# A change to a kernel

A Trainium2 kernel in Tile. Each change is traced through the code before it is run; then its result is given, and at the end why.

## The inputs

The reference program's inputs, by name, type and shape:

~~~text
x: float32 [6250, 256]
src: int32 [206250]
dst: int32 [206250]
L0_gnn_W: float32 [256, 256]
L0_gnn_att_src: float32 [4, 64]
L0_gnn_att_dst: float32 [4, 64]
L0_gnn_bias: float32 [256]
L0_ffn_ln_w: float32 [256]
L0_ffn_ln_b: float32 [256]
L0_ffn_W: float32 [256, 256]
L0_ffn_b: float32 [256]
~~~

## The kernel

This version passes the check below.

~~~python
from contextlib import ExitStack
import concourse.bass as bass
import concourse.tile as tile
from concourse import mybir
from concourse.bass import ds
F32 = mybir.dt.float32
BF16 = mybir.dt.bfloat16
I32 = mybir.dt.int32
AF = mybir.ActivationFunctionType
ALU = mybir.AluOpType
AX = mybir.AxisListType
PSUM = bass.MemoryType.PSUM
DRAM = bass.MemoryType.DRAM
P = 128
C = 256
NH = 4
HD = 64
HW = HD + 2
ROW = NH * HW
EPS = 1e-5
SLOPE = 0.2
N_ITERS = 30
SUBT = 7
GS = 4
GT = SUBT * GS
WIN = 32
BIG = 1e30
PAD_DST = 20000.0
LANES = 4
HEAD = [2, 2]
TAIL = [2, 2, 1]
STEPS = [1]
RS_C = 1.835255410905403e-20
def win_layout(ratio):
    return [max(0, min(WIN - 14, round((P * k + P / 2) / ratio + 0.5 - 7))) for k in range(SUBT)]
def gnn_ffn(tc, x, src, dst, gw, att_s, att_d, gbias, lnw, lnb, fw, fb, out):
    nc = tc.nc
    ctx = ExitStack()
    N = x.shape[0]
    E = src.shape[0]
    NT = -(-E // P)
    NSUB = -(-NT // SUBT)
    NG = -(-NSUB // GS)
    NB = -(-NG * GT // P)
    NTN = -(-N // P)
    n0s = [min(P * t, N - P) for t in range(NTN)]
    ratio = E / N
    CK = win_layout(ratio)
    WW = 14
    NPAD = N + WIN
    tiles_of = [list(range(SUBT * s, min(SUBT * s + SUBT, NT))) for s in range(NSUB)]
    cp = ctx.enter_context(tc.tile_pool(name="const", bufs=1))
    dp = ctx.enter_context(tc.tile_pool(name="dram", bufs=1, space=DRAM))
    tab = dp.tile([N, ROW], F32, name="tab")
    nd3 = dp.tile([NPAD, 24], BF16, name="nd3")
    par = [dp.tile([NPAD, ROW], F32, name=f"par{i}") for i in range(2)]
    smd = dp.tile([NB * P + 2, P], F32, name="smd")
    dld = dp.tile([NSUB, SUBT * P], BF16, name="dld")
    x1d = dp.tile([NTN, P, C], F32, name="x1d")
    ident = cp.tile([P, P], F32, name="ident")
    nc.gpsimd.memset(ident, 0.0)
    nc.gpsimd.affine_select(out=ident, in_=ident, pattern=[[-1, P]], compare_op=ALU.not_equal, fill=1.0, base=0, channel_multiplier=1)
    ones = cp.tile([P, P], F32, name="ones")
    nc.gpsimd.memset(ones, 1.0)
    inv = cp.tile([P, P], F32, name="inv")
    nc.gpsimd.memset(inv, 1.0 / C)
    ninv = cp.tile([P, P], F32, name="ninv")
    nc.gpsimd.memset(ninv, -1.0 / C)
    iow_i = cp.tile([P, WW], I32, name="iow_i")
    nc.gpsimd.iota(iow_i, pattern=[[1, WW]], base=0, channel_multiplier=0)
    iow = cp.tile([P, WW], BF16, name="iow")
    nc.vector.tensor_copy(iow, iow_i)
    iop_i = cp.tile([P, 1], I32, name="iop_i")
    nc.gpsimd.iota(iop_i, pattern=[[0, 1]], base=0, channel_multiplier=1)
    iop2 = cp.tile([P, 1], I32, name="iop2")
    nc.vector.tensor_scalar(iop2, iop_i, WIN - 1, None, ALU.bitwise_and)
    iop = cp.tile([P, 1], F32, name="iop")
    nc.vector.tensor_copy(iop, iop2)
    gb = cp.tile([P, C], F32, name="gb")
    nc.sync.dma_start(gb, gbias.rearrange("(o c) -> o c", o=1).to_broadcast([P, C]))
    srcT = cp.tile([P, NB * P], I32, name="srcT")
    loc = cp.tile([P, NSUB * SUBT], BF16, name="loc")
    d0i = cp.tile([1, NSUB], I32, name="d0i")
    wext = cp.tile([P, 2, ROW + NH], F32, name="wext")
    wq = cp.tile([P, 2, C], F32, name="wq")
    nd8 = cp.tile([P, NTN, 8], F32, name="nd8")
    flag_i = cp.tile([1, 1], I32, name="flag_i")
    def rsqrt(pool, ve, k, tag):
        w = pool.tile([P, k], F32, name=f"{tag}w", tag=f"{tag}w")
        a = pool.tile([P, k], F32, name=f"{tag}a", tag=f"{tag}a")
        nc.vector.tensor_scalar(w.bitcast(I32), ve.bitcast(I32), 1, 0x7FFFFFFF, ALU.logical_shift_right, ALU.bitwise_xor)
        nc.vector.tensor_scalar(w, w, RS_C, None, ALU.mult)
        for _ in range(3):
            nc.vector.tensor_tensor(a, w, w, ALU.mult)
            nc.vector.scalar_tensor_tensor(a, a, -0.5, ve, ALU.mult, ALU.mult)
            nc.vector.scalar_tensor_tensor(w, a, 1.5, w, ALU.add, ALU.mult)
        return w
    with tc.tile_pool(name="pro1", bufs=1) as p1, tc.tile_pool(name="pro2", bufs=2) as p2, \
            tc.tile_pool(name="props", bufs=2, space=PSUM) as pp:
        w0 = p1.tile([P, 2, C], F32, name="w0")
        nc.sync.dma_start(w0, gw.rearrange("(k p) c -> p k c", p=P))
        asb = p1.tile([P, C], F32, name="asb")
        nc.sync.dma_start(asb, att_s.rearrange("h f -> (h f)").rearrange("(o c) -> o c", o=1).to_broadcast([P, C]))
        adb = p1.tile([P, C], F32, name="adb")
        nc.sync.dma_start(adb, att_d.rearrange("h f -> (h f)").rearrange("(o c) -> o c", o=1).to_broadcast([P, C]))
        for k in range(2):
            v = wext[:, k, 0:ROW].rearrange("p (h w) -> p h w", w=HW)
            nc.vector.tensor_copy(v[:, :, 0:HD], w0[:, k, :].rearrange("p (h f) -> p h f", f=HD))
            nc.vector.memset(v[:, :, HD:HD + 1], 0.0)
            for b, o in ((asb, v[:, :, HD + 1:HW]), (adb, wext[:, k, ROW:ROW + NH].unsqueeze(2))):
                m = p2.tile([P, C], F32, name="wm")
                nc.vector.tensor_tensor(m, w0[:, k, :], b, ALU.mult)
                nc.vector.tensor_reduce(o, m.rearrange("p (h f) -> p h f", f=HD), AX.X, ALU.add)
        XB = 8
        for t0 in range(0, NTN, XB):
            ts_ = list(range(t0, min(t0 + XB, NTN)))
            xb = p2.tile([P, XB, C], F32, name="xb")
            full = [t for t in ts_ if P * (t + 1) <= N]
            if full:
                nc.sync.dma_start(xb[:, :len(full), :], x[P * full[0]:P * (full[-1] + 1), :].rearrange("(t p) c -> p t c", p=P))
            if len(full) < len(ts_):
                nc.sync.dma_start(xb[:, len(full), :], x[N - P:N, :])
            st = p2.tile([P, XB, 6], F32, name="st")
            mv = p2.tile([P, XB, 2], F32, name="mv")
            for j in range(len(ts_)):
                nc.vector.bn_stats(st[:, j, :], xb[:, j, :])
                nc.vector.bn_aggr(mv[:, j, :], st[:, j, :])
            k = len(ts_)
            ve = p2.tile([P, XB], F32, name="ve")
            nc.vector.tensor_scalar(ve[:, :k], mv[:, :k, 1], EPS, None, ALU.add)
            r = rsqrt(p2, ve[:, :k], k, "pr")
            for j, t in enumerate(ts_):
                g = p2.tile([P, C], F32, name="g")
                nc.vector.tensor_scalar(g, xb[:, j, :], mv[:, j, 0:1], r[:, j:j + 1], ALU.subtract, ALU.mult)
                gt_ps = pp.tile([P, 2, P], F32, name="gt_ps")
                for c in range(2):
                    nc.tensor.transpose(gt_ps[:, c, :], g[:, c * P:(c + 1) * P], ident)
                gt = p2.tile([P, 2, P], F32, name="gt")
                nc.scalar.copy(gt, gt_ps)
                h_ps = pp.tile([P, ROW + NH], F32, name="h_ps")
                for c in range(2):
                    nc.tensor.matmul(h_ps, gt[:, c, :], wext[:, c, :], start=(c == 0), stop=(c == 1))
                ht = p2.tile([P, ROW], F32, name="ht")
                nc.scalar.copy(ht, h_ps[:, 0:ROW])
                hv = ht.rearrange("p (h w) -> p h w", w=HW)
                nc.gpsimd.memset(hv[:, :, HD:HD + 1], 1.0)
                nc.vector.tensor_copy(nd8[:, t, 0:NH], h_ps[:, ROW:ROW + NH])
                nc.vector.tensor_copy(nd8[:, t, NH:8], hv[:, :, HD + 1])
                nc.sync.dma_start(tab[n0s[t]:n0s[t] + P, :], ht)
        nb3 = p1.tile([P, NTN, 3, 8], BF16, name="nb3")
        rem = p1.tile([P, NTN, 8], F32, name="rem")
        nc.vector.tensor_copy(nb3[:, :, 0, :], nd8)
        nc.vector.tensor_tensor(rem, nd8, nb3[:, :, 0, :], ALU.subtract)
        nc.vector.tensor_copy(nb3[:, :, 1, :], rem)
        nc.vector.tensor_tensor(rem, rem, nb3[:, :, 1, :], ALU.subtract)
        nc.vector.tensor_copy(nb3[:, :, 2, :], rem)
        nf = N // P
        nc.sync.dma_start(nd3[0:nf * P, :].rearrange("(t p) v -> p t v", p=P), nb3[:, :nf, :, :].rearrange("p t a v -> p t (a v)"))
        if nf < NTN:
            o = nf * P - (N - P)
            nc.sync.dma_start(nd3[nf * P:N, :], nb3[o:P, nf, :, :].rearrange("p a v -> p (a v)"))
        zb = p1.tile([P, 24], BF16, name="zb")
        nc.vector.memset(zb, 0.0)
        nc.sync.dma_start(nd3[N:NPAD, :], zb[0:WIN, :])
        zt = p1.tile([P, 4 * ROW], F32, name="zt")
        nc.gpsimd.memset(zt, 0.0)
        for d in par:
            q = NPAD // (4 * P)
            for i in range(q):
                nc.sync.dma_start(d[4 * P * i:4 * P * (i + 1), :].rearrange("(p k) r -> p (k r)", p=P), zt)
            for a in range(4 * P * q, NPAD, P):
                b = min(a + P, NPAD)
                nc.sync.dma_start(d[a:b, :], zt[0:b - a, 0:ROW])
        fwn = p1.tile([P, 2, C], F32, name="fwn")
        nc.sync.dma_start(fwn, fw.rearrange("(k p) c -> p k c", p=P))
        lnc = p1.tile([P, 2, 2], F32, name="lnc")
        nc.sync.dma_start(lnc[:, 0, :], lnw.rearrange("(k p) -> p k", p=P))
        nc.sync.dma_start(lnc[:, 1, :], lnb.rearrange("(k p) -> p k", p=P))
        fbr = p1.tile([1, C], F32, name="fbr")
        nc.sync.dma_start(fbr, fb.rearrange("(o c) -> o c", o=1))
        wt = p1.tile([P, 2, C], F32, name="wt")
        for kc in range(2):
            wt_ps = pp.tile([P, C], F32, name="wt_ps")
            for kd in range(2):
                nc.tensor.transpose(wt_ps[:, kd * P:(kd + 1) * P], fwn[:, kd, kc * P:(kc + 1) * P], ident)
            nc.vector.tensor_copy(wt[:, kc, :], wt_ps)
            nc.vector.tensor_scalar(wq[:, kc, :], wt[:, kc, :], lnc[:, 0, kc:kc + 1], None, ALU.mult)
        kb_ps = pp.tile([P, C], F32, name="wt_ps")
        for kc in range(2):
            lbb = p2.tile([P, P], F32, name="lbb")
            nc.vector.tensor_scalar(lbb, inv, lnc[:, 1, kc:kc + 1], None, ALU.mult)
            nc.tensor.matmul(kb_ps, lbb, wt[:, kc, :], start=(kc == 0), stop=False)
            nc.tensor.matmul(kb_ps, ninv, wq[:, kc, :], start=False, stop=False)
        nc.tensor.matmul(kb_ps, inv[0:1, :], fbr, start=False, stop=True)
        for kc in range(2):
            nc.vector.tensor_tensor(wq[:, kc, :], wq[:, kc, :], kb_ps, ALU.add)
        def load_rows(a, pad, nm):
            r_i = p1.tile([P, NB, P], I32, name=f"{nm}_i")
            nfb = E // (P * P)
            nc.gpsimd.memset(r_i[:, nfb:NB, :], int(pad))
            if nfb:
                nc.sync.dma_start(r_i[:, :nfb, :], a[0:nfb * P * P].rearrange("(b p j) -> p b j", p=P, j=P))
            rest = E - nfb * P * P
            fr = rest // P
            if fr:
                nc.sync.dma_start(r_i[0:fr, nfb, :], a[nfb * P * P:nfb * P * P + fr * P].rearrange("(p j) -> p j", j=P))
            if rest % P:
                nc.sync.dma_start(r_i[fr:fr + 1, nfb, 0:rest % P], a[nfb * P * P + fr * P:E].rearrange("(o j) -> o j", o=1))
            r_f = p1.tile([P, NB, P], F32, name=f"{nm}_f")
            nc.vector.tensor_copy(r_f, r_i)
            return r_f
        sf = load_rows(src, 0, "src")
        df = load_rows(dst, PAD_DST, "dst")
        dstT = p1.tile([P, NB * P], F32, name="dstT")
        for b in range(NB):
            for f, o in ((sf, srcT), (df, dstT)):
                tp = pp.tile([P, P], F32, name="gt_ps")
                nc.tensor.transpose(tp, f[:, b, :], ident)
                nc.vector.tensor_copy(o[:, b * P:(b + 1) * P], tp)
        d0f = p1.tile([1, NSUB], F32, name="d0f")
        nc.vector.tensor_copy(d0f, dstT[0:1, 0:NSUB * SUBT].rearrange("o (s k) -> o s k", k=SUBT)[:, :, 0])
        nc.vector.tensor_copy(d0i, d0f)
        d0_ps = pp.tile([P, NSUB], F32, name="h_ps")
        nc.tensor.matmul(d0_ps, ones[0:1, :], d0f, start=True, stop=True)
        d0b = p1.tile([P, NSUB], F32, name="d0b")
        nc.scalar.copy(d0b, d0_ps)
        lv = loc.rearrange("p (s k) -> p s k", k=SUBT)
        dv = dstT[:, 0:NSUB * SUBT].rearrange("p (s k) -> p s k", k=SUBT)
        for k in range(SUBT):
            nc.vector.scalar_tensor_tensor(lv[:, :, k], dv[:, :, k], float(-CK[k]), d0b, ALU.add, ALU.subtract)
        rowb = p1.tile([1, NB * P + 1], F32, name="rowb")
        nc.vector.memset(rowb[:, 0:1], -1.0)
        nc.sync.dma_start(rowb[:, 1:NB * P + 1], dstT[P - 1:P, :])
        l1 = p1.tile([P, NB, 1], F32, name="l1")
        l1_ps = pp.tile([P, NB], F32, name="h_ps")
        for b in range(NB):
            nc.tensor.matmul(l1_ps[:, b:b + 1], rowb[0:1, b * P:(b + 1) * P], ones[0:1, 0:1], start=True, stop=True)
        nc.vector.tensor_copy(l1[:, :, 0], l1_ps)
        sm = p1.tile([P, NB, P], F32, name="sm")
        nc.vector.tensor_tensor(sm[:, :, 1:P], df[:, :, 1:P], df[:, :, 0:P - 1], ALU.is_equal)
        nc.vector.tensor_tensor(sm[:, :, 0:1], df[:, :, 0:1], l1, ALU.is_equal)
        nc.vector.tensor_scalar(sm, sm, 2 * BIG, -BIG, ALU.mult, ALU.add)
        nc.sync.dma_start(smd[1:NB * P + 1, :].rearrange("(b p) j -> p b j", p=P), sm)
        edge = p1.tile([1, P], F32, name="edge")
        nc.vector.memset(edge, -BIG)
        nc.sync.dma_start(smd[0:1, :], edge)
        nc.sync.dma_start(smd[NB * P + 1:NB * P + 2, :], edge)
        for s0 in range(0, NSUB, P):
            s1 = min(s0 + P, NSUB)
            dl_i = p2.tile([P, SUBT * P], I32, name="dl_i")
            fl = min(s1, E // (SUBT * P))
            if fl < s1:
                nc.gpsimd.memset(dl_i, int(PAD_DST))
            if fl > s0:
                nc.sync.dma_start(dl_i[0:fl - s0, :], dst[s0 * SUBT * P:fl * SUBT * P].rearrange("(p j) -> p j", j=SUBT * P))
            if fl < s1:
                nc.sync.dma_start(dl_i[fl - s0:fl - s0 + 1, 0:E - fl * SUBT * P], dst[fl * SUBT * P:E].rearrange("(o j) -> o j", o=1))
            dl_f = p2.tile([P, SUBT * P], F32, name="dl_f")
            nc.vector.tensor_copy(dl_f[:s1 - s0], dl_i[:s1 - s0])
            dl_b = p2.tile([P, SUBT * P], BF16, name="dl_b")
            nc.vector.tensor_scalar(dl_b[:s1 - s0], dl_f[:s1 - s0], dl_f[:s1 - s0, 0:1], None, ALU.subtract)
            nc.sync.dma_start(dld[s0:s1, :], dl_b[:s1 - s0])
        slack = p1.tile([P, 8], F32, name="slack")
        nc.vector.memset(slack, 1.0)
        dif = p1.tile([P, NB, P - 1], F32, name="dif")
        nc.vector.tensor_tensor(dif, df[:, :, 1:P], df[:, :, 0:P - 1], ALU.subtract)
        nc.vector.tensor_reduce(slack[:, 0:1], dif, AX.XY, ALU.min)
        row = p1.tile([1, NB * P], F32, name="row")
        nc.vector.tensor_tensor(row, dstT[0:1, :], rowb[:, 0:NB * P], ALU.subtract)
        nc.vector.tensor_reduce(slack[0:1, 1:2], row, AX.X, ALU.min)
        nc.vector.tensor_tensor(row[:, 1:NT], dstT[0:1, 1:NT], rowb[:, 0:NT - 1], ALU.subtract)
        nc.vector.tensor_reduce(slack[0:1, 2:3], row[:, 1:NT], AX.X, ALU.min)
        nc.vector.tensor_scalar(slack[0:1, 2:3], slack[0:1, 2:3], -1.0, None, ALU.add)
        mm = p1.tile([P, 4], F32, name="mm")
        nc.vector.memset(mm, 0.0)
        lastp = E - (NT - 1) * P
        nc.vector.tensor_reduce(mm[:, 0:1], loc[:, 0:NT - 1], AX.X, ALU.min)
        nc.vector.tensor_reduce(mm[:, 1:2], loc[:, 0:NT - 1], AX.X, ALU.max)
        nc.vector.tensor_copy(mm[0:lastp, 2:3], loc[0:lastp, NT - 1:NT])
        nc.vector.tensor_copy(slack[:, 3:4], mm[:, 0:1])
        nc.vector.tensor_scalar(slack[:, 4:5], mm[:, 1:2], -1.0, float(WW - 1), ALU.mult, ALU.add)
        nc.vector.tensor_scalar(mm[:, 3:4], mm[:, 2:3], -1.0, float(WW - 1), ALU.mult, ALU.add)
        nc.vector.tensor_tensor(slack[:, 5:6], mm[:, 2:3], mm[:, 3:4], ALU.min)
        nc.vector.tensor_tensor(row[:, 0:NSUB - 2], d0f[:, 2:NSUB], d0f[:, 0:NSUB - 2], ALU.subtract)
        nc.vector.tensor_reduce(slack[0:1, 6:7], row[:, 0:NSUB - 2], AX.X, ALU.min)
        nc.vector.tensor_scalar(slack[0:1, 6:7], slack[0:1, 6:7], float(-WIN), None, ALU.add)
        lin_i = p1.tile([1, NSUB], I32, name="lin_i")
        nc.gpsimd.iota(lin_i, pattern=[[1, NSUB]], base=-2, channel_multiplier=0)
        nc.vector.tensor_copy(row[:, 0:NSUB], lin_i)
        nc.vector.scalar_tensor_tensor(row[:, 0:NSUB], row[:, 0:NSUB], -SUBT * P / ratio, d0f, ALU.mult, ALU.add)
        nc.vector.tensor_reduce(slack[0:1, 7:8], row[:, 0:NSUB], AX.X, ALU.min)
        smin = p1.tile([P, 1], F32, name="smin")
        nc.vector.tensor_reduce(smin, slack, AX.X, ALU.min)
        nc.vector.tensor_scalar(smin, smin, 0.0, None, ALU.is_lt)
        fl_ps = pp.tile([1, 1], F32, name="h_ps")
        nc.tensor.matmul(fl_ps, ones[:, 0:1], smin, start=True, stop=True)
        nc.vector.tensor_copy(flag_i, fl_ps)
    behind = [min(NSUB, int(P * (t + 1) * ratio / (SUBT * P)) + 3) for t in range(NTN)]
    def natural(pool, rows, z0, x1):
        pe = pool.tile([P, ROW], F32, name="pe")
        po = pool.tile([P, ROW], F32, name="po")
        hn = pool.tile([P, ROW], F32, name="hn")
        xt = pool.tile([P, C], F32, name="xt")
        nc.sync.dma_start(pe, par[0][rows, :])
        nc.sync.dma_start(po, par[1][rows, :])
        nc.sync.dma_start(hn, tab[rows, :])
        nc.sync.dma_start(xt, x[rows, :])
        nc.vector.tensor_tensor(pe, pe, po, ALU.add)
        pv = pe.rearrange("p (h w) -> p h w", w=HW)
        hv = hn.rearrange("p (h w) -> p h w", w=HW)
        q = pool.tile([P, 4, NH], F32, name="q")
        den, num = pv[:, :, HD], pv[:, :, HD + 1]
        nc.vector.tensor_scalar(q[:, 0, :], den, 1e-30, None, ALU.max)
        nc.vector.reciprocal(q[:, 0, :], q[:, 0, :])
        nc.vector.tensor_scalar(q[:, 1, :], den, 1e-30, None, ALU.is_lt)
        nc.vector.tensor_tensor(q[:, 0, :], q[:, 0, :], num, ALU.mult)
        nc.vector.tensor_tensor(q[:, 0, :], q[:, 0, :], q[:, 1, :], ALU.max)
        nc.vector.tensor_tensor(q[:, 2, :], den, q[:, 0, :], ALU.add)
        nc.vector.reciprocal(q[:, 2, :], q[:, 2, :])
        av = po[:, 0:C].rearrange("p (h f) -> p h f", f=HD)
        nc.vector.tensor_tensor(av, hv[:, :, 0:HD], q[:, 0, :].unsqueeze(2).to_broadcast([P, NH, HD]), ALU.mult)
        nc.vector.tensor_tensor(av, av, pv[:, :, 0:HD], ALU.add)
        nc.vector.tensor_tensor(av, av, q[:, 2, :].unsqueeze(2).to_broadcast([P, NH, HD]), ALU.mult)
        nc.vector.tensor_tensor(po[:, 0:C], po[:, 0:C], gb, ALU.add)
        nc.vector.scalar_tensor_tensor(x1, po[:, 0:C], 0.0, xt, ALU.max, ALU.add)
        st = pool.tile([P, 6], F32, name="nst")
        mv = pool.tile([P, 2], F32, name="nmv")
        nc.vector.bn_stats(st, x1)
        nc.vector.bn_aggr(mv, st)
        ve = pool.tile([P, 1], F32, name="nve")
        nc.vector.tensor_scalar(ve, mv[:, 1:2], EPS, None, ALU.add)
        r = rsqrt(pool, ve, 1, "nr")
        nc.vector.tensor_scalar(z0, x1, mv[:, 0:1], r, ALU.subtract, ALU.mult)
    def ffn_front(lane, w, z):
        pool, ln = lane
        s = pool.tile([P, w, C], F32, name="s", tag=f"s{ln}")
        st = pool.tile([P, w, 6], F32, name="fst", tag=f"st{ln}")
        mv = pool.tile([P, w, 2], F32, name="fmv", tag=f"mv{ln}")
        for a in range(0, w, 2):
            b, zh = min(a + 2, w), z[a // 2]
            nc.scalar.activation(s[:, a:b, :], zh, AF.Tanh)
            nc.vector.scalar_tensor_tensor(s[:, a:b, :], s[:, a:b, :], 0.01, zh, ALU.mult, ALU.add)
            nc.scalar.activation(s[:, a:b, :], s[:, a:b, :], AF.Silu)
            for j in range(a, b):
                nc.vector.bn_stats(st[:, j, :], s[:, j, :])
                nc.vector.bn_aggr(mv[:, j, :], st[:, j, :])
        ve = pool.tile([P, w], F32, name="fve", tag=f"ve{ln}")
        nc.vector.tensor_scalar(ve, mv[:, :, 1], EPS, None, ALU.add)
        r = rsqrt(pool, ve, w, f"fr{ln}")
        cc = pool.tile([P, w], F32, name="fcc", tag=f"cc{ln}")
        nc.vector.tensor_tensor(cc, mv[:, :, 0], r, ALU.mult)
        nc.vector.tensor_scalar(cc, cc, -1.0, 1.0, ALU.mult, ALU.add)
        return s, r, cc
    def ffn_back(lane, psum, w, s, r, cc):
        pool, ln = lane
        outs = []
        for a in range(0, w, 2):
            n = min(2, w - a)
            tp = psum.tile([P, 2, 2, P], F32, name="tp")
            for j in range(a, a + n):
                nc.scalar.activation(s[:, j, :], s[:, j, :], AF.Identity, scale=r[:, j:j + 1], bias=cc[:, j:j + 1])
                for c in range(2):
                    nc.tensor.transpose(tp[:, c, j - a, :], s[:, j, c * P:(c + 1) * P], ident)
            gt = pool.tile([P, 2, 2, P], F32, name="fgt", tag=f"gt{ln}_{a}")
            nc.scalar.copy(gt[:, :, :n, :], tp[:, :, :n, :])
            zp = psum.tile([P, 2, C], F32, name="zp")
            for j in range(n):
                for c in range(2):
                    nc.tensor.matmul(zp[:, j, :], gt[:, c, j, :], wq[:, c, :], start=(c == 0), stop=(c == 1))
            outs.append(zp[:, :n, :])
        return outs
    def fast():
        with ExitStack() as fx:
            pool = lambda nm, bufs, **kw: fx.enter_context(tc.tile_pool(name=nm, bufs=bufs, **kw))
            hp = pool("hp", 3)
            g1 = pool("g1", 1)
            g2 = pool("g2", 2)
            np_ = pool("np", 2)
            fp = pool("fp", 1)
            ps_f = pool("ps_f", 2, space=PSUM)
            ps_a = pool("ps_a", 2, space=PSUM)
            ps_m = pool("ps_m", 2, space=PSUM)
            sws = []
            for i in range(2):
                sw = g1.tile([P, GT, NH, WIN], F32, name=f"sw{i}")
                nc.gpsimd.memset(sw, 0.0)
                sws.append(sw)
            zrow = g1.tile([1, ROW], BF16, name="zrow")
            nc.vector.memset(zrow, 0.0)
            groups = []
            for g in range(NG):
                groups.append([t for t in range(GT * g, min(GT * g + GT, NT))])
            hs, As = {}, {}
            ad_last, st_last = [], []
            def queued(last, f, *args):
                if len(last) >= 8:
                    with tc.issue_after(last[-8].ins):
                        last.append(f(*args))
                else:
                    last.append(f(*args))
            def gather(g):
                h = hp.tile([P, GT, ROW], F32, name="h")
                for i, t in enumerate(groups[g]):
                    nc.gpsimd.indirect_dma_start(out=h[:, i, :], out_offset=None, in_=tab[:, :], in_offset=bass.IndirectOffsetOnAxis(ap=srcT[:, t:t + 1], axis=0))
                hs[g] = h
            def attend(g):
                tl = groups[g]
                nt = len(tl)
                subs = [s for s in range(GS * g, min(GS * g + GS, NSUB))]
                ns = len(subs)
                h = hs[g]
                hv = h.rearrange("p t (h w) -> p h t w", w=HW)
                ad = g2.tile([P, 24], BF16, name="ad")
                dl = g2.tile([P, SUBT * P], BF16, name="dl")
                def load_ad(q, s):
                    v = nc.sync.value_load(d0i[0:1, s:s + 1], min_val=0, max_val=N - 1)
                    return nc.sync.dma_start(ad[WIN * q:WIN * (q + 1), :], nd3[ds(v, WIN), :])
                for q, s in enumerate(subs):
                    queued(ad_last, load_ad, q, s)
                    nc.sync.dma_start(dl[WIN * q:WIN * (q + 1), :], dld[s:s + 1, :].to_broadcast([WIN, SUBT * P]))
                ot = g2.tile([P, SUBT * P], BF16, name="ot")
                nc.vector.tensor_scalar(ot[:WIN * ns], dl[:WIN * ns], iop[:WIN * ns], None, ALU.is_equal)
                a = g2.tile([P, NH, GT + 2], F32, name="a")
                As[g] = a
                if nt < GT or g == NG - 1:
                    nc.vector.memset(a, 0.0)
                if g == 0:
                    nc.vector.memset(a[:, :, 0:1], 0.0)
                else:
                    nc.vector.tensor_copy(a[:, :, 0], As[g - 1][:, :, GT])
                nc.vector.tensor_copy(a[:, :, 1:1 + nt], hv[:, :, :nt, HD + 1])
                if g + 1 < NG:
                    nc.vector.tensor_copy(a[:, :, GT + 1], hs[g + 1].rearrange("p t (h w) -> p h t w", w=HW)[:, :, 0, HD + 1])
                yield
                sm_g = g2.tile([P, 3 * P + 1], F32, name="sm_g")
                r0 = GT * g
                for hh in range(NH):
                    base = smd[r0:r0 + GT, :]
                    nc.sync.dma_start(sm_g[GT * hh:GT * (hh + 1), :], bass.AP(tensor=base.tensor, offset=base.offset, ap=[[P, GT], [1, 3 * P + 1]]))
                R = NH * GT
                at = ps_m.tile([P, 3, P], F32, name="m")
                for i in range(3):
                    ac = g2.tile([P, NH, GT], F32, name="ac")
                    nc.vector.tensor_copy(ac, a[:, :, i:i + GT])
                    nc.tensor.transpose(at[:R, i, :], ac.rearrange("p h t -> p (h t)"), ident)
                yield
                fw_ = g1.tile([P, 2 * P], F32, name="fw_")
                bw_ = g1.tile([P, 2 * P], F32, name="bw_")
                nc.vector.tensor_tensor_scan(fw_[:R, :], sm_g[:R, 0:2 * P], at[:R, 0:2, :].rearrange("p a b -> p (a b)"), -BIG, ALU.min, ALU.max)
                nc.vector.tensor_tensor_scan(bw_[:R, :][:, ::-1], sm_g[:R, P + 1:3 * P + 1][:, ::-1], at[:R, 1:3, :].rearrange("p a b -> p (a b)")[:, ::-1], -BIG, ALU.min, ALU.max)
                mx_r = g1.tile([P, P], F32, name="mx_r")
                nc.vector.tensor_tensor(mx_r[:R, :], fw_[:R, P:2 * P], bw_[:R, 0:P], ALU.max)
                mt = ps_m.tile([P, NH, GT], F32, name="m")
                nc.tensor.transpose(mt.rearrange("p h t -> p (h t)"), mx_r[:R, :], ident[:R, :R])
                yield
                e8 = g2.tile([P, 8, GT], F32, name="e8")
                for q, s in enumerate(subs):
                    k = len(tiles_of[s])
                    ep = ps_m.tile([P, SUBT, 3, 8], F32, name="m")
                    for j in range(k):
                        nc.tensor.matmul(ep[:, j, :, :].rearrange("p a v -> p (a v)"), ot[WIN * q:WIN * (q + 1), P * j:P * (j + 1)], ad[WIN * q:WIN * (q + 1), :], start=True, stop=True, tile_position=(WIN * q, 0))
                    nc.vector.tensor_reduce(e8[:, :, SUBT * q:SUBT * q + k].rearrange("p v t -> p t v"), ep[:, :k, :, :].rearrange("p t a v -> p t v a"), AX.X, ALU.add)
                yield
                z = g2.tile([P, 3, NH, GT], F32, name="z")
                zz = z[:, :, :, :nt]
                own, adst = e8[:, NH:8, :nt], e8[:, 0:NH, :nt]
                nc.vector.tensor_tensor(zz[:, 0], a[:, :, 1:1 + nt], adst, ALU.add)
                nc.vector.tensor_tensor(zz[:, 1], own, adst, ALU.add)
                nc.vector.tensor_tensor(zz[:, 2], mt[:, :, :nt], own, ALU.max)
                nc.vector.tensor_tensor(zz[:, 2], zz[:, 2], adst, ALU.add)
                for i in range(3):
                    nc.vector.scalar_tensor_tensor(zz[:, i], zz[:, i], SLOPE, zz[:, i], ALU.mult, ALU.max)
                yield
                wt_ = g2.tile([P, NH, GT], F32, name="wt_")
                for i in range(2):
                    nc.vector.tensor_tensor(zz[:, i], zz[:, i], zz[:, 2], ALU.subtract)
                nc.scalar.activation(wt_[:, :, :nt], zz[:, 0], AF.Exp)
                nc.scalar.activation(hv[:, :, :nt, HD + 1], zz[:, 1], AF.Exp)
                yield
                oh = g1.tile([P, GT, WW], F32, name="oh")
                nc.vector.tensor_tensor(oh[:, :nt, :], loc[:, tl[0]:tl[0] + nt].unsqueeze(2).to_broadcast([P, nt, WW]), iow.unsqueeze(1).to_broadcast([P, nt, WW]), ALU.is_equal)
                sw = sws[g % 2]
                swq = sw.rearrange("p (q k) h w -> p q k h w", k=SUBT)
                ohq = oh.rearrange("p (q k) w -> p q k w", k=SUBT)
                wq_ = wt_.rearrange("p h (q k) -> p q k h", k=SUBT)
                for k in range(SUBT):
                    n = sum(1 for s in subs if len(tiles_of[s]) > k)
                    if n:
                        nc.vector.tensor_tensor(swq[:, :n, k, :, CK[k]:CK[k] + WW], ohq[:, :n, k, :].unsqueeze(2).to_broadcast([P, n, NH, WW]), wq_[:, :n, k, :].unsqueeze(3).to_broadcast([P, n, NH, WW]), ALU.mult)
                agg = ps_a.tile([P, ROW], F32, name="agg")
                nc.tensor.matmul(agg, zrow[:, 0:P], zrow, start=True, stop=False)
                for k in range(SUBT):
                    yield
                    for hh in range(NH):
                        for q, s in enumerate(subs):
                            kk = len(tiles_of[s])
                            if k < kk:
                                nc.tensor.matmul(agg[WIN * q:WIN * (q + 1), HW * hh:HW * (hh + 1)], sw[:, SUBT * q + k, hh, :], h[:, SUBT * q + k, HW * hh:HW * (hh + 1)], start=False, stop=(k == kk - 1 and hh == NH - 1), tile_position=(0, WIN * q))
                yield
                pg = g2.tile([P, ROW], F32, name="pg")
                nc.scalar.copy(pg[:WIN * ns], agg[:WIN * ns])
                def store(q, s):
                    v = nc.sync.value_load(d0i[0:1, s:s + 1], min_val=0, max_val=N - 1)
                    return nc.sync.dma_start(par[s % 2][ds(v, WIN), :], pg[WIN * q:WIN * (q + 1), :])
                for q, s in enumerate(subs):
                    queued(st_last, store, q, s)
            sizes = []
            left = NTN - sum(HEAD) - sum(TAIL)
            sizes = HEAD + [4] * (left // 4) + ([left % 4] if left % 4 else []) + TAIL if left > 0 else [1] * NTN
            units = []
            for n in sizes:
                a0 = units[-1][-1] + 1 if units else 0
                units.append(list(range(a0, a0 + n)))
            ready = [max(behind[t] - 1 for t in u) // GS for u in units]
            def finish(u, ln):
                ts_ = units[u]
                w = len(ts_)
                z0 = fp.tile([P, w, C], F32, name="z0", tag=f"z0{ln}")
                for j, t in enumerate(ts_):
                    x1 = np_.tile([P, C], F32, name="x1")
                    natural(np_, slice(n0s[t], n0s[t] + P), z0[:, j, :], x1)
                    nc.sync.dma_start(x1d[t], x1)
                    yield
                z = [z0[:, i:min(i + 2, w), :] for i in range(0, w, 2)]
                for it in range(N_ITERS):
                    f = ffn_front((fp, ln), w, z)
                    yield
                    z = ffn_back((fp, ln), ps_f, w, *f)
                    if it + 1 < N_ITERS:
                        yield
                for j, t in enumerate(ts_):
                    x1 = np_.tile([P, C], F32, name="xr")
                    nc.sync.dma_start(x1, x1d[t])
                    nc.vector.tensor_tensor(x1, x1, z[j // 2][:, j % 2, :], ALU.add)
                    o = P * t - n0s[t]
                    nc.sync.dma_start(out[P * t:n0s[t] + P, :], x1[o:, :])
                yield
            lanes = [None] * LANES
            waiting = []
            turn = [0]
            def ffn_step():
                for i in range(LANES):
                    if lanes[i] is None and waiting:
                        lanes[i] = finish(waiting.pop(0), i)
                for _ in range(LANES):
                    i = turn[0]
                    turn[0] = (i + 1) % LANES
                    if lanes[i] is not None:
                        try:
                            next(lanes[i])
                        except StopIteration:
                            lanes[i] = None
                            return ffn_step()
                        return True
                return False
            gather(0)
            nu = 0
            for g in range(NG):
                if g + 1 < NG:
                    gather(g + 1)
                parts = attend(g)
                n = 0
                for _ in parts:
                    for _ in range(STEPS[n % len(STEPS)]):
                        ffn_step()
                    n += 1
                while nu < len(units) and ready[nu] <= g:
                    waiting.append(nu)
                    nu += 1
            while ffn_step():
                pass
    def slow():
        with ExitStack() as fx:
            pool = lambda nm, bufs, **kw: fx.enter_context(tc.tile_pool(name=nm, bufs=bufs, **kw))
            g1 = pool("s1", 1)
            g2 = pool("s2", 2)
            sd = pool("sd", 1, space=DRAM)
            ps_f = pool("ps_f", 2, space=PSUM)
            ps_s = pool("ps_s", 2, space=PSUM)
            mxd = sd.tile([NPAD, NH], F32, name="mxd")
            ndf = sd.tile([NPAD, 8], F32, name="ndf")
            for t in range(NTN):
                o = P * t - n0s[t]
                nc.sync.dma_start(ndf[P * t:n0s[t] + P, :], nd8[o:P, t, :])
                nc.sync.dma_start(mxd[P * t:n0s[t] + P, :], nd8[o:P, t, NH:8])
            z8 = g1.tile([P, 8], F32, name="z8")
            nc.vector.memset(z8, 0.0)
            nc.sync.dma_start(ndf[N:NPAD, :], z8[0:WIN, :])
            nc.sync.dma_start(mxd[N:NPAD, :], z8[0:WIN, 0:NH])
            def edges(e0, n):
                si = g2.tile([P, 1], I32, name="si")
                di = g2.tile([P, 1], I32, name="di")
                if n < P:
                    nc.vector.memset(si, 0)
                    nc.vector.memset(di, N)
                nc.sync.dma_start(si[:n], src[ds(e0, n)].rearrange("(p o) -> p o", o=1))
                nc.sync.dma_start(di[:n], dst[ds(e0, n)].rearrange("(p o) -> p o", o=1))
                dfl = g2.tile([P, 1], F32, name="dfl")
                nc.vector.tensor_copy(dfl, di)
                dfb = g2.tile([P, P], F32, name="dfb")
                nc.vector.tensor_copy(dfb, dfl.to_broadcast([P, P]))
                dp_ = ps_s.tile([P, P], F32, name="sp")
                nc.tensor.transpose(dp_, dfb, ident)
                eq = g2.tile([P, P], F32, name="eq")
                nc.vector.tensor_scalar(eq, dp_, dfl, None, ALU.is_equal)
                h = g2.tile([P, ROW], F32, name="sh")
                nc.gpsimd.indirect_dma_start(out=h, out_offset=None, in_=tab[:, :], in_offset=bass.IndirectOffsetOnAxis(ap=si, axis=0))
                mg = g2.tile([P, NH], F32, name="mg")
                nc.gpsimd.indirect_dma_start(out=mg, out_offset=None, in_=mxd[:, :], in_offset=bass.IndirectOffsetOnAxis(ap=di, axis=0))
                return di, eq, h, h.rearrange("p (h w) -> p h w", w=HW), mg
            def maxima(e0, n):
                di, eq, h, hv, mg = edges(e0, n)
                nc.vector.tensor_scalar(eq, eq, BIG, -BIG, ALU.mult, ALU.add)
                for hh in range(NH):
                    ab = g2.tile([P, P], F32, name="ab")
                    nc.vector.tensor_copy(ab, hv[:, hh, HD + 1:HW].to_broadcast([P, P]))
                    ap_ = ps_s.tile([P, P], F32, name="sp")
                    nc.tensor.transpose(ap_, ab, ident)
                    nc.vector.tensor_tensor(ab, ap_, eq, ALU.add)
                    mh = g2.tile([P, 1], F32, name="mh")
                    nc.vector.tensor_reduce(mh, ab, AX.X, ALU.max)
                    nc.vector.tensor_tensor(mg[:, hh:hh + 1], mg[:, hh:hh + 1], mh, ALU.max)
                nc.gpsimd.indirect_dma_start(out=mxd[:, :], out_offset=bass.IndirectOffsetOnAxis(ap=di, axis=0), in_=mg, in_offset=None)
            def sums(e0, n):
                di, eq, h, hv, mg = edges(e0, n)
                v = g2.tile([P, 8], F32, name="v")
                nc.gpsimd.indirect_dma_start(out=v, out_offset=None, in_=ndf[:, :], in_offset=bass.IndirectOffsetOnAxis(ap=di, axis=0))
                cur = g2.tile([P, ROW], F32, name="cur")
                nc.gpsimd.indirect_dma_start(out=cur, out_offset=None, in_=par[0][:, :], in_offset=bass.IndirectOffsetOnAxis(ap=di, axis=0))
                z = g2.tile([P, 3, NH], F32, name="sz")
                nc.vector.tensor_tensor(z[:, 0], hv[:, :, HD + 1], v[:, 0:NH], ALU.add)
                nc.vector.tensor_tensor(z[:, 1], v[:, NH:8], v[:, 0:NH], ALU.add)
                nc.vector.tensor_tensor(z[:, 2], mg, v[:, 0:NH], ALU.add)
                nc.vector.scalar_tensor_tensor(z, z, SLOPE, z, ALU.mult, ALU.max)
                for i in range(2):
                    nc.vector.tensor_tensor(z[:, i], z[:, i], z[:, 2], ALU.subtract)
                wu = g2.tile([P, 2, NH], F32, name="wu")
                nc.scalar.activation(wu, z[:, 0:2], AF.Exp)
                nc.vector.tensor_copy(hv[:, :, HD + 1], wu[:, 1])
                nc.vector.tensor_tensor(hv, hv, wu[:, 0].unsqueeze(2).to_broadcast([P, NH, HW]), ALU.mult)
                sp = ps_s.tile([P, ROW], F32, name="sp")
                nc.tensor.matmul(sp, eq, h, start=True, stop=True)
                nc.vector.tensor_tensor(cur, cur, sp, ALU.add)
                nc.gpsimd.indirect_dma_start(out=par[0][:, :], out_offset=bass.IndirectOffsetOnAxis(ap=di, axis=0), in_=cur, in_offset=None)
            for step in (maxima, sums):
                with tc.For_i(0, E // P, 1) as i:
                    step(i * P, P)
                if E % P:
                    step(E // P * P, E % P)
            def nodes(n0, first):
                z0 = g2.tile([P, C], F32, name="sz0")
                x1 = g2.tile([P, C], F32, name="sx1")
                natural(g2, ds(n0, P), z0, x1)
                z = [z0.unsqueeze(1)]
                for _ in range(N_ITERS):
                    z = ffn_back((g2, 0), ps_f, 1, *ffn_front((g2, 0), 1, z))
                nc.vector.tensor_tensor(x1, x1, z[0][:, 0, :], ALU.add)
                nc.sync.dma_start(out[ds(n0 + first, P - first), :], x1[first:, :])
            with tc.For_i(0, N // P, 1) as i:
                nodes(i * P, 0)
            if N % P:
                nodes(N - P, P - N % P)
    flag = nc.values_load(flag_i[0:1, 0:1], min_val=0, max_val=P)
    with tc.If(flag < 1) as cmp:
        fast()
    with cmp.Else():
        slow()
    ctx.close()
_INS = ['x', 'src', 'dst', 'L0_gnn_W', 'L0_gnn_att_src', 'L0_gnn_att_dst', 'L0_gnn_bias', 'L0_ffn_ln_w', 'L0_ffn_ln_b', 'L0_ffn_W', 'L0_ffn_b']
_OUTS = [((6250, 256), 'float32')]
def kernel(**inputs):
    import numpy as _np
    import concourse.bacc as _bacc
    import concourse.tile as _tile
    from concourse import mybir as _mybir
    from concourse.bass_utils import run_bass_kernel_spmd as _run
    nc = _bacc.Bacc("TRN2", target_bir_lowering=False, num_devices=1)
    arrays, args = {}, []
    for name in _INS:
        a = _np.ascontiguousarray(inputs[name])
        arrays[f"in_{name}_dram"] = a
        args.append(nc.dram_tensor(f"in_{name}_dram", a.shape, _mybir.dt.from_np(a.dtype), kind="ExternalInput").ap())
    for i, (shape, dtype) in enumerate(_OUTS):
        dt = _mybir.dt.from_np(_np.dtype(dtype))
        args.append(nc.dram_tensor(f"out_{i}_dram", shape, dt, kind="ExternalOutput").ap())
    with _tile.TileContext(nc) as tc:
        gnn_ffn(tc, *args)
    r = _run(nc, [arrays], core_ids=[0])
    got = tuple(r.results[0][f"out_{i}_dram"] for i in range(len(_OUTS)))
    return got[0]
~~~

## The check

Each version is built for the chip and then run in the instruction-level simulator with its race detector on. The run must end, and the outputs must be finite and agree with the reference within bounds. A version can fail by a data race, a semaphore race, a deadlock, NaN or inf, wrong values, a read of memory that it has not written, or a refusal by the build. The simulator fills memory that was never written with NaN and refuses most reads of bytes that still belong to an earlier tile. Tile gives a tile its slot at its first write; tiles of one tag take their slots in the order in which the code first writes them, while other ready work may be reordered; a deadlock over slots is found when the kernel is built.

## Change 1, to the kernel above

~~~diff
--- before.py
+++ after.py
@@ -26,7 +26,7 @@
 WIN = 32
 BIG = 1e30
 PAD_DST = 20000.0
-LANES = 4
+LANES = 3
 HEAD = [2, 2]
 TAIL = [2, 2, 1]
 STEPS = [1]
@@ -356,14 +356,14 @@
         outs = []
         for a in range(0, w, 2):
             n = min(2, w - a)
-            tp = psum.tile([P, 2, 2, P], F32, name="tp")
+            tp = psum.tile([P, 2, 2, P], F32, name="tp", tag=f"ps{ln}_{a}")
             for j in range(a, a + n):
                 nc.scalar.activation(s[:, j, :], s[:, j, :], AF.Identity, scale=r[:, j:j + 1], bias=cc[:, j:j + 1])
                 for c in range(2):
                     nc.tensor.transpose(tp[:, c, j - a, :], s[:, j, c * P:(c + 1) * P], ident)
             gt = pool.tile([P, 2, 2, P], F32, name="fgt", tag=f"gt{ln}_{a}")
             nc.scalar.copy(gt[:, :, :n, :], tp[:, :, :n, :])
-            zp = psum.tile([P, 2, C], F32, name="zp")
+            zp = psum.tile([P, 2, C], F32, name="zp", tag=f"ps{ln}_{a}")
             for j in range(n):
                 for c in range(2):
                     nc.tensor.matmul(zp[:, j, :], gt[:, c, j, :], wq[:, c, :], start=(c == 0), stop=(c == 1))
@@ -377,9 +377,9 @@
             g2 = pool("g2", 2)
             np_ = pool("np", 2)
             fp = pool("fp", 1)
-            ps_f = pool("ps_f", 2, space=PSUM)
-            ps_a = pool("ps_a", 2, space=PSUM)
-            ps_m = pool("ps_m", 2, space=PSUM)
+            ps_f = pool("ps_f", 1, space=PSUM)
+            ps_a = pool("ps_a", 1, space=PSUM)
+            ps_m = pool("ps_m", 1, space=PSUM)
             sws = []
             for i in range(2):
                 sw = g1.tile([P, GT, NH, WIN], F32, name=f"sw{i}")
~~~

### Trace

1. The hunks in order.
   - `LANES = 3`: fewer `finish` generators alive at once; lane tags such as `z0{ln}` and `s{ln}` now run over 0 to 2.
   - `tp` in `ffn_back`: tag becomes `ps{ln}_{a}`.
   - `zp` in `ffn_back`: the same tag, so `tp` and `zp` of one lane and half share slots.
   - `ps_f` in `fast`: bufs 2 to 1.
   - `ps_a` (tile `agg`): bufs 2 to 1.
   - `ps_m` (tiles `at`, `mt`, `ep`, all `name="m"`): bufs 2 to 1.

2. Do the PSUM banks fit? `tp` is 2·2·128·4 = 2048 bytes and `zp` 2·256·4 = 2048 bytes, one bank each. Lanes 0 to 2 with `a` in {0, 2} give at most six tags of one slot: at most 6 banks. `agg` is 264·4 = 1056 bytes, 1 bank; "m" is 1 bank. The total is at most 8 of the 8 banks the Trainium skill gives per partition. The old sum was tp 2, zp 2, agg 2, m 2 = 8, which also shows that `at`, `mt` and `ep` share one tag by their name: separate tags for the three would have made 12 banks. In `slow`, `ps_f` keeps bufs 2 with only the tag `ps0_0`, plus "sp" with 2: 4 banks. Space holds.

3. `LANES = 3`: N = 6250 gives NTN = 49, and HEAD 4 + ten units of 4 + TAIL 5 make 14 units. `ffn_step` takes `turn[0]` modulo LANES and fills a free lane from `waiting`; the last `while ffn_step()` drains the rest. Every unit is still processed, with w at most 4, so `a` is 0 or 2 only. SBUF use shrinks by a lane.

4. Can the shared `tp`/`zp` tag lock up with one slot? Trip 0: `tp` at a = 0 is written by transposes and read by `nc.scalar.copy(gt...)`, then released; `zp` takes the slot, and its matmuls need only `gt` and `wq`. Trip 1: `ffn_front` reads both halves of `z` in Tanh and in `scalar_tensor_tensor(s, s, 0.01, zh, ...)`; the next `tp` at a = 0 is first written after `s` is normalised, which already follows those reads. A middle trip is identical. On trip 29 `zp` is read by the add into `xr` before that lane's generator ends, hence before the lane's next unit. No later tile feeds an earlier reader here, so this tag is acyclic.

5. `agg` with one slot: the zero matmul opens it, the k-loop accumulates, and `nc.scalar.copy(pg[:WIN * ns], agg[:WIN * ns])` is its only reader. Group g+1's `agg` comes after that copy in the code, and the copy needs nothing from it. Only overlap is lost.

6. Tag "m" with one slot, group 0, in first-write order: `at`, `mt`, `ep` for q = 0, 1, 2, 3. `at` takes the slot and its last readers are the two scans. `mt` is a transpose of `mx_r`, which follows both scans, so `at` can be released first and `mt` takes the slot.

7. When is `mt` released? Its sole reader is `nc.vector.tensor_tensor(zz[:, 2], mt[:, :, :nt], own, ALU.max)`, where `own` is `e8[:, NH:8, :nt]`. `e8` is filled by `tensor_reduce(e8[...], ep...)` for each q, and each `ep` is another "m" tile whose first write is the matmul with `ot` and `ad`. So `ep` for q = 0 needs the slot held by `mt`; `mt` frees it only after the max; the max needs `e8`; `e8` needs `ep`. Could reordering help? The first-write order within the tag puts `mt` before `ep`, and the data dependency through `own` fixes the max after the reduces. No copy of `mt` to SBUF stands between.

8. Compared with two slots: `mt` held one while the four `ep` tiles passed through the other, each freed by its own reduce. That second slot is what closed the cycle formerly.

9. The remaining question is whether the branch matters: `fast()` is traced under `tc.If` regardless of the flag, so its slots are assigned at build. The cycle lies in group 0 and does not depend on the data or E.

10. Weighing: the bank sum, the lane tags and `agg` hold. The `mt`/`ep` wait cycle on the single "m" slot is certain on every schedule and is met while the kernel is built, before any value is computed. The forecast is a deadlock over slots.

Verdict before the run: it deadlocks (chance of passing: 3 in 100).

### Result

The version deadlocked.

~~~text
DeadlockException: Deadlock detected!
Tile agg_2127 (needed by I-2128, InstMatmult from kernel.py::491) is waiting for a slot of tag 'agg' (without tag= or offset=, a tile's tag is its name) of pool 'ps_a' (bufs=1); all of that tag's slots are held by agg_1752.
Tile oh_2118 (needed by I-2119, InstTensorTensor from kernel.py::481) is waiting for a slot of tag 'oh' (without tag= or offset=, a tile's tag is its name) of pool 'g1' (bufs=1); all of that tag's slots are held by oh_1743.
Tile ad_2368 (needed by I-2379, InstDMACopy from kernel.py::417) is waiting for a slot of tag 'ad' (without tag= or offset=, a tile's tag is its name) of pool 'g2' (bufs=2); all of that tag's slots are held by ad_1618, ad_1993.
Tile m_1694 (needed by I-1695, InstMatmult from kernel.py::461) is waiting for a slot of tag 'm' (without tag= or offset=, a tile's tag is its name) of pool 'ps_m' (bufs=1); all of that tag's slots are held by m_1691.
Tile ot_2414 (needed by I-2415, InstTensorScalarPtr from kernel.py::422) is waiting for a slot of tag 'ot' (without tag= or offset=, a tile's tag is its name) of pool 'g2' (bufs=2); all of that tag's slots are held by ot_1664, ot_2039.
Tile sm_g_2840 (needed by I-2841, InstDMACopy from kernel.py::439) is waiting for a slot of tag 'sm_g' (without tag= or offset=, a tile's tag is its name) of pool 'g2' (bufs=2); all of that tag's slots are held by sm_g_2045, sm_g_2420.
Tile dl_3460 (needed by I-3471, InstDMACopy from kernel.py::420) is waiting for a slot of tag 'dl' (without tag= or offset=, a tile's tag is its name) of pool 'g2' (bufs=2); all of that tag's slots are held by dl_2369, dl_2744.
Tile hn_4853 (needed by I-4857, InstDMACopy from kernel.py::306) is waiting for a slot of tag 'hn' (without tag= or offset=, a tile's tag is its name) of pool 'np' (bufs=2); all of that tag's slots are held by hn_2799, hn_2858.
[cut]
~~~

## Trying a fix

Step 7 found it: m_1694, needed by I-1695 at line 461, is the first `ep`; m_1691, holding `ps_m` (bufs=1), is `mt`. The message is cut. Since step 2 counts up to all 8 banks, the repair evacuates `mt` to SBUF before `ep`.

~~~diff
--- before.py
+++ after.py
@@ -453,4 +453,6 @@
                 mt = ps_m.tile([P, NH, GT], F32, name="m")
                 nc.tensor.transpose(mt.rearrange("p h t -> p (h t)"), mx_r[:R, :], ident[:R, :R])
+                mts = g2.tile([P, NH, GT], F32, name="mts")
+                nc.vector.tensor_copy(mts, mt)
                 yield
                 e8 = g2.tile([P, 8, GT], F32, name="e8")
@@ -467,5 +469,5 @@
                 nc.vector.tensor_tensor(zz[:, 0], a[:, :, 1:1 + nt], adst, ALU.add)
                 nc.vector.tensor_tensor(zz[:, 1], own, adst, ALU.add)
-                nc.vector.tensor_tensor(zz[:, 2], mt[:, :, :nt], own, ALU.max)
+                nc.vector.tensor_tensor(zz[:, 2], mts[:, :, :nt], own, ALU.max)
                 nc.vector.tensor_tensor(zz[:, 2], zz[:, 2], adst, ALU.add)
                 for i in range(3):
~~~

The copy becomes the only reader of `mt` and needs nothing from `ep`, so every "m" tile is released before the next is first written. `mts` adds 2 × 448 = 896 bytes per partition, less than the dropped lane's `z0` and `s` freed; PSUM stays within 8 banks. The transpose fills all 112 columns that the copy reads. `agg` and the lane tags have their last readers before the next first write, so a hidden second deadlock is unlikely. Chance of passing: 92 in 100.

The patched version passed the check.

The pass confirms that the wait over "m" is gone and that no second fault shows in the check; the patched version was not run on a chip. The patch cures the fault for the check. It keeps every line of the change and adds one SBUF copy per group. Another place, not run, is the "agg" slot: in the code, `mt` is last read before its group's `agg` is first written, and `agg` is copied out before the next group's `mt`.

## Why change 1 failed

The deciding rule is that a slot stays held until its tile's last reader has run, so with one slot that reader may need nothing computed from a later tile of the tag. It follows from the code and the message. Before the change, `bufs=2` left one "m" slot for the `ep` tiles while `mt` held the other.

On a chip. The build stops while the instructions are being ordered, so no program exists and nothing reaches a chip.

The trace in hindsight. The forecast of the trace was right, by the right cause. Step 7 decided it, following `mt` through `own` to `e8` and back to `ep`; step 6 gave the first-write order. The last remark of step 7, that no copy of `mt` to SBUF stands between, also names the place of the repair.

Step 3 miscounts the units: HEAD gives 2, the fours give 10 and TAIL gives 3, which is 15 and not 14; nothing in the forecast rests on it. The last sentence of step 8 is misworded: the second slot kept the cycle from closing.

The patched version keeps 3 lanes, the shared `tp`/`zp` tag and single slots for `ps_f`, `ps_a` and `ps_m`, and passes. That settles the doubts of steps 2 to 5 for the build and the simulator; the `agg` wait in the message therefore needs no fault of its own.

To carry over. When a change leaves a tag with one slot, list the tiles that share the tag in first-write order and check that no reader of a tile needs anything computed from a later tile of that tag.
